# A change to a kernel

A Trainium2 kernel in raw Bass. Each change is traced through the code before it is run; then its result is given, and at the end why.

## The inputs

The reference program's inputs, by name, type and shape:

~~~text
L0_attn_x: float32 [1, 8192, 512]
L0_attn_W_q: float32 [512, 512]
L0_attn_W_k: float32 [512, 512]
L0_attn_W_v: float32 [512, 512]
L0_attn_W_o: float32 [512, 512]
L0_attn_beta_param: float32 [16]
L0_ffn_attention_mask: float32 [4, 1, 2048, 2048]
L0_ffn_position_ids: int32 [4, 2048]
L0_ffn_router_w: float32 [512, 1]
L0_ffn_router_b: float32 [1]
L0_ffn_wq: float32 [512, 512]
L0_ffn_wk: float32 [512, 512]
L0_ffn_wv: float32 [512, 512]
L0_ffn_wo: float32 [512, 512]
L0_ffn_w1: float32 [512, 2048]
L0_ffn_w2: float32 [2048, 512]
L0_ffn_ln1: float32 [512]
L0_ffn_ln2: float32 [512]
~~~

## The kernel

This version passes the check below. Parts that the changes do not touch are left out, as marked.

~~~python
from contextlib import ExitStack
import numpy as np
import concourse.bass as bass
from concourse import mybir
F32 = mybir.dt.float32
F32R = mybir.dt.float32r
BF16 = mybir.dt.bfloat16
I32 = mybir.dt.int32
U32 = mybir.dt.uint32
ALU = mybir.AluOpType
ACT = mybir.ActivationFunctionType
AX = mybir.AxisListType
def alone(eng, sem):
    eng.sem_inc(sem, 1)
P = 128
NEG = -1.0e30
MAGIC = 1597463007.0
def bc(t, n):
# ... lines 19 to 25 stand in the diff
    SEG = 64
    G = D // P
    J = P // DK
    TILES = 2
    SEGS = 4
    BT = TILES * P
    NB = T // BT
    VW = DK + 1
    SCALE = float(DK) ** -0.5
    with ExitStack() as ctx:
        def sb(name, shape, dt=F32):
            return ctx.enter_context(nc.sbuf_tensor(name, shape, dt))
        def sem(name):
            return ctx.enter_context(nc.semaphore(name))
        wq, wk, wv, wo = [(sb(f"{n}_high", [P, G, D], F32R), sb(f"{n}_low", [P, G, D], F32R))
                          for n in ("wq", "wk", "wv", "wo")]
        rw = sb("rw", [P, D])
        rb = sb("rb", [P, 1])
        ident = sb("ident", [P, P])
# ... lines 45 to 53 left out
        xn = sb("xn", [P, 2, TILES, D])
        xu = sb("xu", [P, 2, TILES, D])
        junk = sb("junk", [P, D])
        stats = sb("stats", [P, TILES, 6])
        mv = sb("mv", [P, TILES, 2])
        var = sb("var", [P, TILES])
        rstd = sb("rstd", [P, TILES])
# ... lines 61 to 80 left out
        w2 = sb("w2", [P, 2, TILES, H])
# ... lines 82 to 85 left out
        w1 = sb("w1", [P, J, G])
# ... lines 87 to 95 left out
        S = ctx.enter_context(nc.psum_tensor("S", [P, J, 512], F32))
        AB = ctx.enter_context(nc.psum_tensor("AB", [P, 2, G, 2, DK], F32))
        AM = ctx.enter_context(nc.psum_tensor("AM", [P, 512], F32))
        s_w = [sem(f"s_w{i}") for i in range(4)]
        s_wh = sem("s_wh")
        s_wl = sem("s_wl")
        s_xh = sem("s_xh")
        s_ah = sem("s_ah")
# ... lines 104 to 109 stand in the diff
        s_const = sem("s_const")
        s_beta = sem("s_beta")
        s_be = sem("s_be")
        s_dve = sem("s_dve")
        s_ln = sem("s_ln")
# ... lines 115 to 139 left out
        FIRST = (["XF1", "QT1", "KT1", "V1", "SK1", "DEN", "DNT"],
                 ["XF0", "QT0", "KT0", "V0", "SK0", "XT0", "XT1"])
# ... lines 142 to 169 left out
        def moved(eng, name, m):
            b, k = use(name, m)
# ... lines 172 to 177 stand in the diff
        raw_weights = ((QT, wq), (KT, wk), (SQT, wv), (SK, wo))
        block = ctx.enter_context(nc.Block())
        @block.sync
        def _(sp):
            sp.sem_inc(s_of, 2)
            for n in range(2):
                sp.dma_start(xin[:, n, :, :], x_t[n]).then_inc(s_x[n], 16)
            for n, d in enumerate((wqT, wkT, wvT, woT)):
                sp.dma_start(raw_weights[n][0][:, :, :, :].rearrange("p a b n -> p (a b n)")
                             .rearrange("p (c n) -> p c n", c=G),
                             d.rearrange("(c p) n -> p c n", p=P)).then_inc(s_w[n], 16)
            def shift_v(m, p):
                moved(sp, "V1", m)
                for src, dst in halves:
                    sp.dma_start(VS[dst:dst + 32, p, :, :, :], DV[src:src + 32, p, :, 1, :, :]).then_inc(s_vs[p], 16)
            def store(h, n, a, name):
                moved(sp, name, h)
# ... lines 195 to 210 stand in the diff
                half(i * 2, 0)
                half(i * 2 + 1, 1)
            half(NB - 2, 0, ln=False)
            half(NB - 1, 1, ln=False, stage1=False)
# ... lines 215 to 220 stand in the diff
            pool.dma_start(rb[:, :], router_b.broadcast_to([P, 1])).then_inc(s_rows, 16)
            pool.dma_start(bt[:, :], beta.broadcast_to([P, H])).then_inc(s_rows, 16)
# ... lines 223 to 235 left out
            pool.memset(junk[:, :], 0.0).then_inc(s_c0, 1)
# ... lines 237 to 261 left out
            def rows(n2, m, a):
                pool.wait_ge(s_t2, n2 + 2)
                pool.wait_ge(s_t1, n2 + 2)
                pool.tensor_tensor(As[:, :], T1[:, :], T2[:, :], ALU.add).then_inc(s_as, 1)
                pool.wait_ge(s_as, n2 + 2)
# ... lines 267 to 370 left out
        def _(dve):
            done = [0]
            def link(ins):
                done[0] += 1
                ins.then_inc(s_dve, 1)
                dve.wait_ge(s_dve, done[0])
# ... lines 377 to 392 left out
                        done[0] += 1
            def deviation():
# ... lines 395 to 400 stand in the diff
                ins.then_inc(s_ln, 1)
                dve.scalar_tensor_tensor(out=nmr[:, p, :], in0=mv[:, :, 0], scalar=-1.0, in1=rstd[:, :],
# ... lines 403 to 409 left out
            def low_x(m, n2, name, k):
                bank, free = got(dve, f"{name}{k}", m)
                dve.wait_ge(s_xh, n2 + (k + 1))
                dve.tensor_tensor(xnT[1][:, 2 * k:2 * k + 2, :], bank[:, :].rearrange("p (c t) -> p c t", c=2),
                                  xnT[0][:, 2 * k:2 * k + 2, :].bitcast(F32), ALU.subtract).then_inc(free, 1)
# ... lines 415 to 603 left out
        def _(pe):
# ... lines 605 to 833 left out
            half(NB - 2, PAIRS, 0, ln=False)
# ... lines 835 to 841 stand in the diff
    BIG = 65536.0
    KNEG = float(N - K + 1)
    ROUND = 12582912.0
    STEPS = [(28, 7)] + [(s, 15) for s in range(24, -1, -4)]
    PART = 16
    PARTS = NT // PART
    with ExitStack() as ctx:
        def sb(name, shape, dt=F32):
            return ctx.enter_context(nc.sbuf_tensor(name, shape, dt))
        def sem(name):
            return ctx.enter_context(nc.semaphore(name))
        onesP = sb("onesP", [P, P])
        before = sb("before", [P, P])
        oneT = sb("oneT", [P, NT])
        laneu = sb("laneu", [P, P], U32)
        lane = sb("lane", [P, P])
# ... lines 858 to 879 left out
        run = sb("run", [P, NT])
        place = sb("place", [P, NT])
# ... lines 882 to 888 stand in the diff
        pc = ctx.enter_context(nc.psum_tensor("pc", [P, 512], F32))
        pp = ctx.enter_context(nc.psum_tensor("pp", [P, 512], F32))
        pt = ctx.enter_context(nc.psum_tensor("pt", [P, 512], F32))
        pl = ctx.enter_context(nc.psum_tensor("pl", [P, 512], F32))
        s_k0 = sem("s_k0")
        s_k = sem("s_k")
# ... lines 895 to 897 left out
        s_x = sem("s_mark")
# ... lines 899 to 904 stand in the diff
            pool.iota(laneu[:, :], pattern=[[1, P]], base=0, channel_multiplier=0)
            pool.iota(baseu[:, :], pattern=[[P, NT]], base=0, channel_multiplier=0)
            pool.iota(rowu[:, :], pattern=[[0, 1]], base=0, channel_multiplier=1)
            pool.memset(onesP[:, :], 1.0)
            pool.memset(oneT[:, :], 1.0)
            for n, (s, _) in enumerate(STEPS):
                pool.memset(weight[:, n, :], float(2 ** s))
            pool.memset(before[:, :], 1.0).then_inc(s_k0, 1)
            pool.wait_ge(s_k0, 1)
# ... lines 914 to 919 stand in the diff
            def total(n, c):
# ... lines 921 to 926 left out
            for n, x in enumerate((eq, chosen)):
                pe.wait_ge(s_x, n + 1)
                pe.matmul(pp[:, 0:NT], before[:, :], x[:, :], start=True, stop=True)
                pe.matmul(pt[:, 0:NT], onesP[:, :], x[:, :], start=True, stop=True).then_inc(s_pre, 1)
# ... lines 931 to 939 stand in the diff
            def link(ins):
                done[0] += 1
                ins.then_inc(s_step, 1)
                dve.wait_ge(s_step, done[0])
            def count(src, level, op, n, out):
                dve.scalar_tensor_tensor(out=out, in0=src, scalar=level, in1=oneT[:, :], op0=op, op1=ALU.mult,
                                         accum_out=cnt[:, 0:1]).then_inc(s_cnt, 1)
                dve.wait_ge(s_tot, n + 1)
            dve.wait_ge(s_k, 1)
# ... lines 949 to 995 left out
            link(dve.tensor_tensor(at_slot[:, :, :], bc(slot[:, :], Q), bm(lane[:, 0:Q], NT), ALU.is_equal))
            dve.tensor_tensor(number[:, :, 0, :], at_slot[:, :, :], bc(basef[:, :], Q), ALU.mult)
# ... lines 998 to 1006 stand in the diff
    if guess:
        link(dve.tensor_scalar(y.bitcast(I32), v.bitcast(I32), -0.5, MAGIC, ALU.mult, ALU.add))
    for _ in range(steps):
# ... lines 1010 to 1018 stand in the diff
    Q = idx.shape[1]
    K = Q * P
    G = D // P
    J = P // DK
    CC = C // P
    FC = F // P
    HF = DK // 2
    INV = 1.0 / np.sqrt(np.float32(DK))
    freq = (np.float32(1.0) / np.float32(10000.0) ** (np.arange(0, DK, 2, dtype=np.float32) / np.float32(DK)))
    TWO_PI = 2.0 * np.pi
# ... lines 1029 to 1031 left out
    ROUND = 12582912.0
    PI = float(np.nextafter(np.float32(np.pi), np.float32(0)))
    with ExitStack() as ctx:
        def sb(name, shape, dt=F32, c=ctx):
            return c.enter_context(nc.sbuf_tensor(name, shape, dt))
        def sem(name, c=ctx):
            return c.enter_context(nc.semaphore(name))
        ident = sb("ident2", [P, P])
        xs = sb("xs", [P, Q, D])
# ... lines 1041 to 1043 left out
        cidx = sb("cidx", [P, Q], U32)
        l2 = sb("l2", [P, D])
        xs2 = sb("xs2", [P, Q, D])
        x1T = sb("x1T", [P, G, K])
        ms = sb("ms", [P, Q])
        rr = sb("rr", [P, Q])
        rt = sb("rt", [P, Q])
        mid = ctx.enter_context(ExitStack())
        qrow = xs2
# ... lines 1053 to 1069 stand in the diff
            sin = sb("sin", [P, Q, HF], c=c1)
            cos = sb("cos", [P, Q, HF], c=c1)
# ... lines 1072 to 1113 stand in the diff
            s_kh = sem("s_kh", c1)
# ... lines 1115 to 1194 stand in the diff
                def link(ins):
# ... lines 1196 to 1299 stand in the diff
                        for j in range(4):
                            h = 4 * g + j
# ... lines 1302 to 1307 stand in the diff
            qst = sb("qst", [P, H, 4, DK], F32R, c=c2_)
            mc = sb("mc", [P, 2, K], c=c2_)
# ... lines 1310 to 1360 left out
            def _(sp):
                sp.dma_start(wo[:, :, :], wo_d.rearrange("(c p) n -> p c n", p=P)).then_inc(s_w, 16)
            @block.gpsimd
            def _(pool):
                for t in range(Q):
                    if t >= 2:
                        pool.wait_ge(s_sm, (t - 1) * H + 1)
                    pool.indirect_dma_start(mc[:, t % 2, :], None, cols_dram,
                                            bass.IndirectOffsetOnAxis(ap=cidx[:, t:t + 1], axis=0))\
                        .then_inc(s_mg[t % 2], 16)
                for b in range(2):
                    pool.wait_ge(s_mg[b], 16 * (Q // 2))
# ... lines 1373 to 1435 left out
                def link(ins):
                    done[0] += 1
                    ins.then_inc(s_dv, 1)
                    dve.wait_ge(s_dv, done[0])
# ... lines 1440 to 1564 left out
                def project(t):
                    pe.wait_ge(s_otc, t + 1)
                    for g in range(G):
                        ins = pe.matmul(Wp[:, :], OnT[:, g, :], wo[:, g, :], start=g == 0, stop=g == G - 1)
                    ins.then_inc(s_wo, 1)
# ... lines 1570 to 1629 left out
def mlp(nc, rest, fin, x1T, wsel, w1_d, w2_d, idx, out):
    Q = rest.shape[1]
    D = rest.shape[2]
    F = w1_d.shape[1]
    K = Q * P
    G = D // P
    FC = F // P
    NT = 2 * P
# ... lines 1638 to 1640 left out
    PARTS = ((0, 0), (0, 1), (1, 0))
    with ExitStack() as ctx:
        def sb(name, shape, dt=F32):
            return ctx.enter_context(nc.sbuf_tensor(name, shape, dt))
        def sem(name):
            return ctx.enter_context(nc.semaphore(name))
        w1 = [sb(f"w1m{i}", [P, G, F], F32R) for i in range(2)]
        w2 = [sb(f"w2m{i}", [P, FC, D], F32R) for i in range(2)]
# ... lines 1649 to 1654 left out
        s_wd = [sem(f"s_wd{i}") for i in range(SLOTS)]
# ... lines 1656 to 1682 left out
        block = ctx.enter_context(nc.Block())
        @block.sync
        def _(sp):
            for n in range(2 * PAIRS):
                if n >= SLOTS:
                    sp.wait_ge(s_wl, n - SLOTS + 1)
                sp.dma_start(place(n), sources[n][1]).then_inc(s_wd[n % SLOTS], 16)
# ... lines 1690 to 1706 left out
            def rows(n):
                u, k = n // PAIRS, n % PAIRS
                if u == 0:
                    pe.wait_ge(s_wl, second(k) + 1)
                pe.wait_ge(s_gl, n + 1)
                if k == 0 and u >= 2:
                    pe.wait_ge(s_f, (u - 1) * QU)
                for q in range(QU):
                    for e in range(2):
                        f = 2 * k + e
                        for m, (hg, hw) in enumerate(PARTS):
                            ins = pe.matmul(yb[(u % 2) * QU + q][:, :], gT[hg][:, n % 4, e, q * P:q * P + P],
                                            w2[hw][:, f, :], start=f + m == 0, stop=f == FC - 1 and m == 2)
                ins.then_inc(s_y, 1)
# ... lines 1721 to 1749 left out
        def _(dve):
# ... lines 1751 to 1767 left out
            for n in range(U * PAIRS):
# ... lines 1769 to 1779 left out
                dve.tensor_tensor(gT[1][:, n % 4, :, :], g, gT[0][:, n % 4, :, :].bitcast(F32),
                                  ALU.subtract).then_inc(s_gl, 1)
# ... lines 1782 to 1785 left out
        def _(pool):
            for q in range(Q):
                pool.wait_ge(s_f, q + 1)
                n = P if q < Q - 1 else P - 1
                pool.indirect_dma_start(out, bass.IndirectOffsetOnAxis(ap=idx[0:n, q:q + 1], axis=0),
                                        fin[0:n, q, :], None, compute_op=ALU.add).then_inc(s_o, 16)
            pool.wait_ge(s_o, 16 * Q)
def build(nc, x, wqT, wkT, wvT, woT, beta, maskT, positions, router_w, router_b, wq, wk, wv, wo, w1, w2, ln1, ln2,
# ... lines 1794 to 1808 stand in the diff
    from concourse import mybir as _mybir
    from concourse.bass_utils import run_bass_kernel_spmd as _run
    def attn(name):
        return _np.asarray(inputs["L0_attn_" + name])
    def ffn(name):
        return _np.asarray(inputs["L0_ffn_" + name])
    arrays = {
        "x": attn("x")[0],
        "wqT": attn("W_q").T, "wkT": attn("W_k").T, "wvT": attn("W_v").T, "woT": attn("W_o").T,
        "beta": attn("beta_param")[None],
        "maskT": ffn("attention_mask")[0, 0].T, "positions": ffn("position_ids")[0][:, None],
        "router_w": ffn("router_w"), "router_b": ffn("router_b")[None],
        "wq": ffn("wq"), "wk": ffn("wk"), "wv": ffn("wv"), "wo": ffn("wo"), "w1": ffn("w1"), "w2": ffn("w2"),
        "ln1": ffn("ln1")[None], "ln2": ffn("ln2")[None],
    }
    arrays = {"in_" + k: _np.ascontiguousarray(v) for k, v in arrays.items()}
    nc = _bacc.Bacc("TRN2", target_bir_lowering=False, num_devices=1)
    args = [nc.dram_tensor(k, v.shape, _mybir.dt.from_np(v.dtype), kind="ExternalInput").ap()
            for k, v in arrays.items()]
    rows = arrays["in_x"].shape
# ... lines 1829 to 1832 left out
~~~

## The check

Each version is built for the chip and then run in the instruction-level simulator with its race detector on. The run must end, and the outputs must be finite and agree with the reference within bounds. A version can fail by a data race, a semaphore race, a deadlock, NaN or inf, wrong values, a read of memory that it has not written, or a refusal by the build. The simulator fills memory that was never written with NaN and refuses most reads of bytes that still belong to an earlier tile.

## Change 1, to the kernel above

~~~diff
--- before.py
+++ after.py
@@ -19,7 +19,7 @@
     return t.rearrange("p (m o) -> p m o", o=1).broadcast_to([t.shape[0], t.shape[1], n])
 def bm(t, m):
     return t.rearrange("p (o n) -> p o n", o=1).broadcast_to([t.shape[0], m, t.shape[1]])
-def infini_attention(nc, x, wqT, wkT, wvT, woT, beta, router_w, router_b, out, wcol):
+def infini_attention(nc, x, wqT, wkT, wvT, woT, beta, router_w, router_b, out, wcol, normed):
     T, D = x.shape
     H = beta.shape[1]
     DK = D // H
@@ -104,6 +104,7 @@
         s_xu = sem("s_xu")
         s_rows = sem("s_rows")
         s_x = [sem("s_x0"), sem("s_x1")]
+        s_xs = [sem("s_xs0"), sem("s_xs1")]
         s_alone_pe = sem("s_alone_pe")
         s_alone_dve = sem("s_alone_dve")
         s_c0 = sem("s_c0")
@@ -172,6 +173,7 @@
             eng.wait_ge(s_free[b], k + 1)
         x_t = x.rearrange("(n a p) d -> n p a d", a=TILES, p=P)
         out_t = out.rearrange("(n p) d -> n p d", p=P)
+        normed_t = normed.rearrange("(n a p) d -> n p a d", a=TILES, p=P)
         halves = [(32 * 0, 32 * 1), (32 * 2, 32 * 3)]
         PAIRS = NB // 2 - 1
         assert NB == 2 * PAIRS + 2 and PAIRS > 1
@@ -195,16 +197,23 @@
                 sp.dma_start(out_t[n], outt[:, a, :]).then_inc(s_od, 16)
                 sp.wait_ge(s_od, n * 16 + 16)
                 sp.sem_inc(s_of, 1)
+            def keep_rows(n):
+                sp.wait_ge(s_ln, n + 1)
+                sp.dma_start(normed_t[n], xn[:, n % 2, :, :]).then_inc(s_xs[n % 2], 16)
             def half(m, p, first=False, ln=True, stage1=True):
                 if ln:
                     sp.wait_ge(s_xu, m + 1)
                     sp.dma_start(xin[:, p, :, :], x_t[m + 2]).then_inc(s_x[p], 16)
+                if not first and stage1:
+                    keep_rows(m + 1)
                 if not first:
                     store(m - 1, m * 2 - 2, 0, "OUT0")
                     store(m, m * 2 - 1, 1, "OUT1")
                 if stage1:
                     shift_v(m, 1 - p)
             shift_v(None, 0)
+            keep_rows(0)
+            keep_rows(1)
             half(0, 0, first=True)
             half(1, 1)
             for i in range(1, PAIRS):
@@ -215,6 +224,8 @@
             store(NB - 1, 2 * NB - 2, 0, "OUT0")
             store(NB, 2 * NB - 1, 1, "OUT1")
             sp.wait_ge(s_od, 32 * NB)
+            for p in range(2):
+                sp.wait_ge(s_xs[p], 16 * (NB // 2))
         @block.gpsimd
         def _(pool):
             pool.dma_start(rw[:, :], router_w.rearrange("d a -> a d").broadcast_to([P, D])).then_inc(s_rows, 16)
@@ -395,6 +406,8 @@
                 link(dve.tensor_scalar(var[:, :], mv[:, :, 1], 1e-5, None, ALU.add))
                 rsqrt(dve, link, rstd[:, :], var[:, :], nwt[:, :])
             def normalise(n, p):
+                if n >= 2:
+                    dve.wait_ge(s_xs[p], 16 * (n // 2))
                 for a in range(TILES):
                     ins = dve.tensor_scalar(xn[:, p, a, :], xin[:, p, a, :], mv[:, a, 0:1], rstd[:, a:a + 1],
                                             ALU.subtract, ALU.mult)
@@ -835,7 +848,7 @@
             half(NB - 1, PAIRS, 1, ln=False, stage1=False)
             as_transposes(NB, 2 * NB - 1, 1)
             out_proj(NB, 1)
-def select_tokens(nc, w, thr, idx, K):
+def select_tokens(nc, w, thr, idx, K, weights, rows, l1, ident, inv, freq):
     NT = w.shape[1]
     N = P * NT
     Q = K // P
@@ -882,7 +895,7 @@
         away = sb("away", [P, NT])
         line = sb("line", [P, NT])
         slot = sb("slot", [P, NT])
-        at_line = sb("at_line", [P, NT, P], BF16)
+        at_line = sb("at_line", [P, 2, PART, P], BF16)
         at_slot = sb("at_slot", [P, NT, Q])
         number = sb("number", [P, NT, 2, Q], BF16)
         listed = sb("listed", [P, 2, Q])
@@ -899,6 +912,12 @@
         s_pre = sem("s_pre")
         s_line = sem("s_line")
         s_list = sem("s_list")
+        s_wd = [sem(f"s_wd2{n}") for n in range(len(weights))]
+        s_rows = sem("s_rows3")
+        s_scaled = sem("s_scaled")
+        s_high = sem("s_high")
+        s_low = sem("s_low")
+        s_diag = sem("s_diag")
         block = ctx.enter_context(nc.Block())
         @block.gpsimd
         def _(pool):
@@ -914,6 +933,36 @@
             pool.affine_select(out=before[:, :], in_=before[:, :], compare_op=ALU.is_gt, fill=0.0,
                                base=0, pattern=[[1, P]], channel_multiplier=-1).then_inc(s_k, 1)
             pool.wait_ge(s_k, 1)
+            for c in range(len(freq)):
+                pool.memset(inv[:, c:c + 1], float(freq[c]))
+            pool.memset(ident[:, :], 0.0).then_inc(s_diag, 1)
+            pool.wait_ge(s_diag, 1)
+            pool.affine_select(out=ident[:, :], in_=ident[:, :], compare_op=ALU.not_equal, fill=1.0,
+                               base=0, pattern=[[-1, P]], channel_multiplier=1)
+            for n, (raw, high, _) in enumerate(weights):
+                pool.wait_ge(s_high, n + 1)
+                pool.tensor_tensor(raw[:, :, :].bitcast(F32R).rearrange("p c n -> p (c n)"),
+                                   raw[:, :, :].rearrange("p c n -> p (c n)"),
+                                   high[:, :, :].bitcast(F32).rearrange("p c n -> p (c n)"),
+                                   ALU.subtract).then_inc(s_low, 1)
+            pool.wait_ge(s_low, len(weights))
+        @block.sync
+        def _(sp):
+            for dst, d in rows:
+                sp.dma_start(dst, d).then_inc(s_rows, 16)
+            for n, (raw, _, d) in enumerate(weights):
+                sp.dma_start(raw[:, :, :], d.rearrange("(c p) n -> p c n", p=P)).then_inc(s_wd[n], 16)
+            sp.wait_ge(s_rows, 16 * len(rows))
+        @block.scalar
+        def _(act):
+            act.wait_ge(s_rows, 16 * len(rows))
+            for n, (raw, high, _) in enumerate(weights):
+                act.wait_ge(s_wd[n], 16)
+                for c in range(raw.shape[1]):
+                    act.activation(raw[:, c, :], raw[:, c, :], ACT.Copy, scale=l1[:, c:c + 1]).then_inc(s_scaled, 1)
+                act.wait_ge(s_scaled, (n + 1) * raw.shape[1])
+                act.activation(high[:, :, :].rearrange("p c n -> p (c n)"), raw[:, :, :].rearrange("p c n -> p (c n)"),
+                               ACT.Copy).then_inc(s_high, 1)
         @block.tensor
         def _(pe):
             pe.wait_ge(s_k, 1)
@@ -931,9 +980,9 @@
             for c in range(PARTS):
                 pe.wait_ge(s_line, c + 1)
                 for j in range(c * PART, c * PART + PART):
-                    ins = pe.matmul(pl[:, 0:2 * Q], at_line[:, j, :], number[:, j, :, :].rearrange("p a q -> p (a q)"),
+                    ins = pe.matmul(pl[:, 0:2 * Q], at_line[:, c % 2, j - c * PART, :], number[:, j, :, :].rearrange("p a q -> p (a q)"),
                                     start=j == 0, stop=j == NT - 1)
-            ins.then_inc(s_list, 1)
+                ins.then_inc(s_list, 1)
         @block.vector
         def _(dve):
             done = [0]
@@ -998,9 +1047,11 @@
             dve.tensor_scalar(number[:, :, 1, :], at_slot[:, :, :], row[:, 0:1], None, ALU.mult)
             for c in range(PARTS):
                 j = slice(c * PART, c * PART + PART)
-                dve.tensor_tensor(at_line[:, j, :], bc(line[:, j], P), bm(lane[:, :], PART), ALU.is_equal)\
+                if c >= 2:
+                    dve.wait_ge(s_list, c - 1)
+                dve.tensor_tensor(at_line[:, c % 2, :, :], bc(line[:, j], P), bm(lane[:, :], PART), ALU.is_equal)\
                    .then_inc(s_line, 1)
-            dve.wait_ge(s_list, 1)
+            dve.wait_ge(s_list, PARTS)
             link(dve.tensor_copy(listed[:, :, :], pl[:, 0:2 * Q].rearrange("p (a q) -> p a q", a=2)))
             link(dve.tensor_tensor(idx[:, :], listed[:, 0, :], listed[:, 1, :], ALU.add))
 def rsqrt(dve, link, y, v, t, steps=4, guess=True):
@@ -1010,9 +1061,9 @@
         link(dve.scalar_tensor_tensor(out=t, in0=y, scalar=-0.5, in1=y, op0=ALU.mult, op1=ALU.mult))
         link(dve.tensor_tensor(t, t, v, ALU.mult))
         link(dve.scalar_tensor_tensor(out=y, in0=t, scalar=1.5, in1=y, op0=ALU.add, op1=ALU.mult))
-def feed_forward(nc, x, maskT, positions, router_w, router_b, wq_d, wk_d, wv_d, wo_d, w1_d, w2_d, ln1, ln2,
-                 thr, idx, out, cols_dram):
-    D = x.shape[1]
+def feed_forward(nc, normed, maskT, positions, router_w, router_b, wq_d, wk_d, wv_d, wo_d, w1_d, w2_d, ln1, ln2,
+                 w, thr, idx, out, cols_dram):
+    D = normed.shape[1]
     F = w1_d.shape[1]
     C = maskT.shape[0]
     H, DK = 16, 32
@@ -1053,17 +1104,25 @@
         KS = sb("KS", [P, H, K], F32R, c=mid)
         V = sb("V2", [P, Q, D], c=mid)
         with ExitStack() as c1:
-            wq = sb("wq2", [P, G, D], c=c1)
-            wk = sb("wk2", [P, G, D], c=c1)
-            wv = x1T[:, 0:2, :].rearrange("p g (a n) -> p (g a) n", n=D)
-            mrow = x1T[:, 2:4, :]
+            raw = [sb(f"wqkv{n}_low", [P, G, D], c=c1) for n in range(3)]
+            high = [sb(f"wqkv{n}_high", [P, G, D], F32R, c=c1) for n in range(3)]
+            low = [r[:, :, :].bitcast(F32R) for r in raw]
+            l1 = sb("l1", [P, G], c=c1)
             rw = sb("rw2", [P, D], c=c1)
             rb = sb("rb2", [P, 1], c=c1)
+            inv = sb("inv", [P, HF], c=c1)
+            select_tokens(nc, w, thr, idx, K,
+                          [(raw[n], high[n], d) for n, d in enumerate((wq_d, wk_d, wv_d))],
+                          [(l1[:, :], ln1.rearrange("a (c p) -> p (a c)", p=P)),
+                           (l2[:, :], ln2.broadcast_to([P, D])),
+                           (rw[:, :], router_w.rearrange("d a -> a d").broadcast_to([P, D])),
+                           (rb[:, :], router_b.broadcast_to([P, 1]))],
+                          l1, ident, inv, freq)
+            mcol = x1T[:, 0:2, :]
+            mrow = x1T[:, 2:4, :]
             pos = sb("pos", [P, Q], I32, c=c1)
             posf = sb("posf", [P, Q], c=c1)
-            l1 = sb("l1", [P, D], c=c1)
             c2 = sb("c2", [P, 2, Q], U32, c=c1)
-            inv = sb("inv", [P, HF], c=c1)
             ang = sb("ang", [P, Q * HF], c=c1)
             turn = sb("turn", [P, Q * HF], c=c1)
             angc = sb("angc", [P, Q * HF], c=c1)
@@ -1072,42 +1131,29 @@
             coss = sb("coss", [P, 2, Q, HF], c=c1)
             sins = sb("sins", [P, 2, Q, HF], c=c1)
             nsins = sb("nsins", [P, 2, Q, HF], c=c1)
-            stats = sb("stats2", [P, Q, 6], c=c1)
-            mv = sb("mv2", [P, Q, 2], c=c1)
-            var = sb("var2", [P, Q], c=c1)
-            rstd = sb("rstd2", [P, Q], c=c1)
-            rt0 = sb("rt0", [P, Q], c=c1)
             hn = sb("hn", [P, D], c=c1)
-            hnT = sb("hnT", [P, G, P], c=c1)
+            hnT = [sb(f"hnT{i}", [P, G, P], F32R, c=c1) for i in range(2)]
             qa = sb("qa", [P, D], c=c1)
-            junk = qa
             qb = sb("qb", [P, D], c=c1)
-            junk2 = sb("junk2", [P, 1], c=c1)
             krow = sb("krow", [P, D], c=c1)
             kst = sb("kst", [P, H, 4, DK], F32R, c=c1)
-            mcol = sb("mcol", [P, 2, P * 8], c=c1)
             bank = [c1.enter_context(nc.psum_tensor(f"fb{i}", [P, 512], F32)) for i in range(6)]
             tb = [c1.enter_context(nc.psum_tensor(f"ft{i}", [P, 512], F32)) for i in range(2)]
-            s_w = sem("s_w2", c1)
-            s_xg = sem("s_xg", c1)
-            s_rows = sem("s_rows2", c1)
-            s_pos = sem("s_pos", c1)
+            s_xg = [sem(f"s_xg{q}", c1) for q in range(Q)]
+            s_pos = [sem("s_pos0", c1), sem("s_pos1", c1)]
             s_ci = sem("s_ci", c1)
             s_mr = [sem("s_mr0", c1), sem("s_mr1", c1)]
             s_mt = sem("s_mt", c1)
             s_mc = sem("s_mc", c1)
             s_mw = [sem("s_mw0", c1), sem("s_mw1", c1)]
-            s_k0 = sem("s_l0", c1)
-            s_k = sem("s_l", c1)
             s_st = sem("s_st", c1)
-            s_pool = sem("s_pool", c1)
-            s_xn = sem("s_xn", c1)
             s_ms = sem("s_ms", c1)
             s_ang = sem("s_ang", c1)
             s_sin = sem("s_sin", c1)
             s_hn = sem("s_hn", c1)
             s_ht = sem("s_ht", c1)
-            s_hc = sem("s_hc", c1)
+            s_hh = sem("s_hh", c1)
+            s_hl = sem("s_hl", c1)
             s_q = sem("s_q2", c1)
             s_vc = sem("s_vc", c1)
             s_r = sem("s_r", c1)
@@ -1115,80 +1161,101 @@
             s_kl = sem("s_kl", c1)
             s_rt = sem("s_rt", c1)
             s_kt = sem("s_kt", c1)
+            FIRST = 2
+            EARLY = (slice(0, FIRST), slice(FIRST, Q))
+            MASK_FROM = 2
+            UNITS = 2 * Q
+            def unit(t, place):
+                u = (t - MASK_FROM) * 4 + place
+                return u if t >= MASK_FROM and u < UNITS else None
             block = c1.enter_context(nc.Block())
             @block.sync
             def _(sp):
-                for w_, d_ in ((wq, wq_d), (wk, wk_d), (wv, wv_d)):
-                    sp.dma_start(w_[:, :, :], d_.rearrange("(c p) n -> p c n", p=P)).then_inc(s_w, 16)
-                for r_, d_ in ((l1, ln1), (l2, ln2)):
-                    sp.dma_start(r_[:, :], d_.broadcast_to([P, D])).then_inc(s_w, 16)
-                sp.dma_start(rw[:, :], router_w.rearrange("d a -> a d").broadcast_to([P, D])).then_inc(s_w, 16)
-                sp.dma_start(rb[:, :], router_b.broadcast_to([P, 1])).then_inc(s_w, 16)
-                for t in range(Q):
-                    for hh in range(2):
-                        n = 2 * t + hh
-                        sp.wait_ge(s_mc, 2 * n + 2)
-                        dst = cols_dram.rearrange("(u c p) k -> u p c k", u=2, p=P)[hh, :, :, t * P:t * P + P]
-                        sp.dma_start(dst, mcol[:, hh, :].rearrange("p (c k) -> p c k", k=P)).then_inc(s_mw[hh], 16)
+                for u in range(UNITS):
+                    t, hh = u // 2, u % 2
+                    sp.wait_ge(s_mc, 2 * u + 2)
+                    dst = cols_dram.rearrange("(u c p) k -> u p c k", u=2, p=P)[hh, :, :, t * P:t * P + P]
+                    sp.dma_start(dst, mcol[:, hh, :].rearrange("p (c k) -> p c k", k=P)).then_inc(s_mw[hh], 16)
             @block.gpsimd
             def _(pool):
-                for q in range(Q):
-                    pool.indirect_dma_start(xs[:, q, :], None, x,
-                                            bass.IndirectOffsetOnAxis(ap=idx[:, q:q + 1], axis=0)).then_inc(s_xg, 16)
+                def rows(q):
+                    pool.indirect_dma_start(xs[:, q, :], None, normed,
+                                            bass.IndirectOffsetOnAxis(ap=idx[:, q:q + 1], axis=0)).then_inc(s_xg[q], 16)
+                def places(q):
+                    pool.indirect_dma_start(pos[:, q:q + 1], None, positions,
+                                            bass.IndirectOffsetOnAxis(ap=cidx[:, q:q + 1], axis=0))\
+                        .then_inc(s_pos[0 if q < FIRST else 1], 16)
+                for q in range(FIRST):
+                    rows(q)
                 pool.wait_ge(s_ci, 1)
-                for q in range(Q):
-                    pool.indirect_dma_start(pos[:, q:q + 1], None, positions,
-                                            bass.IndirectOffsetOnAxis(ap=cidx[:, q:q + 1], axis=0)).then_inc(s_pos, 16)
-                pool.memset(ident[:, :], 0.0)
-                for c in range(HF):
-                    pool.memset(inv[:, c:c + 1], float(freq[c]))
-                pool.memset(junk2[:, :], 0.0).then_inc(s_k0, 1)
-                pool.wait_ge(s_k0, 1)
-                pool.affine_select(out=ident[:, :], in_=ident[:, :], compare_op=ALU.not_equal, fill=1.0,
-                                   base=0, pattern=[[-1, P]], channel_multiplier=1).then_inc(s_k, 1)
-                for t in range(Q):
-                    for hh in range(2):
-                        n = 2 * t + hh
-                        if t > 0:
-                            pool.wait_ge(s_mt, 2 * (n - 2) + 2)
-                        pool.indirect_dma_start(mrow[:, hh, :], None, maskT.rearrange("c (u e) -> (c u) e", u=2),
-                                                bass.IndirectOffsetOnAxis(ap=c2[:, hh, t:t + 1], axis=0)).then_inc(s_mr[hh], 16)
+                for q in range(FIRST):
+                    places(q)
+                for q in range(FIRST, Q):
+                    rows(q)
+                for q in range(FIRST, Q):
+                    places(q)
+                for u in range(UNITS):
+                    t, hh = u // 2, u % 2
+                    if u >= 2:
+                        pool.wait_ge(s_mt, 2 * (u - 2) + 2)
+                    pool.indirect_dma_start(mrow[:, hh, :], None, maskT.rearrange("c (u e) -> (c u) e", u=2),
+                                            bass.IndirectOffsetOnAxis(ap=c2[:, hh, t:t + 1], axis=0)).then_inc(s_mr[hh], 16)
                 for hh in range(2):
                     pool.wait_ge(s_mw[hh], 16 * Q)
             def stacked(row):
                 return row.rearrange("p (h o d) -> p h o d", o=1, d=DK).broadcast_to([P, H, 2, DK])
             @block.scalar
             def _(act):
-                def masks(t):
-                    for hh in range(2):
-                        for e in range(2):
-                            n = 4 * t + 2 * hh + e
-                            act.wait_ge(s_mt, n + 1)
-                            if t > 0 and e == 0:
-                                act.wait_ge(s_mw[hh], 16 * t)
-                            act.activation(mcol[:, hh, e * 512:e * 512 + 512], tb[n % 2][:, :], ACT.Copy).then_inc(s_mc, 1)
-                for q in range(Q):
-                    act.wait_ge(s_xn, q + 1)
-                    if q > 0:
-                        act.wait_ge(s_ms, q)
-                    act.activation(junk[:, :], xs[:, q, :], ACT.Square, accum_out=ms[:, q:q + 1]).then_inc(s_ms, 1)
-                act.wait_ge(s_ang, 1)
-                act.activation(sin[:, :, :].rearrange("p q f -> p (q f)"), ang[:, :], ACT.Sin)
-                act.activation(cos[:, :, :].rearrange("p q f -> p (q f)"), angc[:, :], ACT.Sin).then_inc(s_sin, 1)
-                for t in range(Q):
+                def masks(u):
+                    if u is None:
+                        return
+                    t, hh = u // 2, u % 2
+                    for e in range(2):
+                        n = 2 * u + e
+                        act.wait_ge(s_mt, n + 1)
+                        if t > 0 and e == 0:
+                            act.wait_ge(s_mw[hh], 16 * t)
+                        act.activation(mcol[:, hh, e * 512:e * 512 + 512], tb[n % 2][:, :], ACT.Copy).then_inc(s_mc, 1)
+                def square(q):
+                    act.wait_ge(s_xg[q], 16)
+                    act.activation(V[:, Q - 1, :], xs[:, q, :], ACT.Square, accum_out=ms[:, q:q + 1]).then_inc(s_ms, 1)
+                def high_h(t):
                     act.wait_ge(s_ht, t + 1)
-                    act.activation(hnT[:, :, :], bank[0][:, :].rearrange("p (g k) -> p g k", g=G), ACT.Copy).then_inc(s_hc, 1)
-                    act.wait_ge(s_q, 3 * t + 3)
-                    act.activation(V[:, t, :], bank[3][:, :], ACT.Copy).then_inc(s_vc, 1)
-                    masks(t)
+                    act.activation(hnT[0][:, :, :], bank[0][:, :].rearrange("p (g k) -> p g k", g=G), ACT.Copy)\
+                       .then_inc(s_hh, 1)
+                def waves(n):
+                    act.wait_ge(s_ang, n + 1)
+                    f = slice(EARLY[n].start * HF, EARLY[n].stop * HF)
+                    act.activation(sin[:, EARLY[n], :].rearrange("p q f -> p (q f)"), ang[:, f], ACT.Sin)
+                    act.activation(cos[:, EARLY[n], :].rearrange("p q f -> p (q f)"), angc[:, f], ACT.Sin).then_inc(s_sin, 1)
+                def stacks(t, gs):
                     cols = slice(t * P, t * P + P)
-                    act.wait_ge(s_r, 2 * t + 2)
-                    act.activation(kst[:, :, 0:4:2, :], stacked(krow[:, :]), ACT.Copy).then_inc(s_kh, 1)
-                    for g in range(G):
+                    for g in gs:
                         act.wait_ge(s_rt, G * t + g + 1)
                         act.activation(KS[:, 4 * g:4 * g + 4, cols],
                                        bank[4 + g % 2][:, :].rearrange("p (h k) -> p h k", h=4), ACT.Copy)\
                            .then_inc(s_kt, 1)
+                for q in range(FIRST):
+                    square(q)
+                high_h(0)
+                for q in range(FIRST, Q):
+                    square(q)
+                waves(0)
+                for t in range(Q):
+                    masks(unit(t, 0))
+                    masks(unit(t, 1))
+                    act.wait_ge(s_r, 2 * t + 2)
+                    act.activation(kst[:, :, 0:4:2, :], stacked(krow[:, :]), ACT.Copy).then_inc(s_kh, 1)
+                    act.wait_ge(s_q, 3 * t + 3)
+                    act.activation(V[:, t, :], bank[3][:, :], ACT.Copy).then_inc(s_vc, 1)
+                    if t + 1 < Q:
+                        high_h(t + 1)
+                    if t == 0:
+                        waves(1)
+                    stacks(t, (0, 1))
+                    masks(unit(t, 2))
+                    stacks(t, (2, 3))
+                    masks(unit(t, 3))
             @block.vector
             def _(dve):
                 done = [0]
@@ -1196,104 +1263,123 @@
                     done[0] += 1
                     ins.then_inc(s_st, 1)
                     dve.wait_ge(s_st, done[0])
-                def angles():
-                    dve.wait_ge(s_pos, 16 * Q)
-                    dve.wait_ge(s_k, 1)
-                    link(dve.tensor_copy(posf[:, :], pos[:, :]))
-                    a3 = ang[:, :].rearrange("p (q f) -> p q f", q=Q)
-                    link(dve.tensor_tensor(a3, bc(posf[:, :], HF), bm(inv[:, :], Q), ALU.mult))
-                    link(dve.tensor_scalar(turn[:, :], ang[:, :], 1.0 / TWO_PI, None, ALU.mult))
-                    link(dve.tensor_scalar(turn[:, :], turn[:, :], ROUND, -ROUND, ALU.add, ALU.add))
+                def angles(n):
+                    q = EARLY[n]
+                    size = q.stop - q.start
+                    f = slice(q.start * HF, q.stop * HF)
+                    dve.wait_ge(s_pos[n], 16 * size)
+                    link(dve.tensor_copy(posf[:, q], pos[:, q]))
+                    a3 = ang[:, f].rearrange("p (q f) -> p q f", q=size)
+                    link(dve.tensor_tensor(a3, bc(posf[:, q], HF), bm(inv[:, :], size), ALU.mult))
+                    link(dve.tensor_scalar(turn[:, f], ang[:, f], 1.0 / TWO_PI, None, ALU.mult))
+                    link(dve.tensor_scalar(turn[:, f], turn[:, f], ROUND, -ROUND, ALU.add, ALU.add))
                     for c in (C1, C2, C3):
-                        link(dve.scalar_tensor_tensor(out=ang[:, :], in0=turn[:, :], scalar=-c, in1=ang[:, :],
+                        link(dve.scalar_tensor_tensor(out=ang[:, f], in0=turn[:, f], scalar=-c, in1=ang[:, f],
                                                       op0=ALU.mult, op1=ALU.add))
-                    link(dve.tensor_scalar(ang[:, :], ang[:, :], PI, -PI, ALU.min, ALU.max))
-                    link(dve.tensor_scalar(angc[:, :], ang[:, :], TWO_PI / 4, None, ALU.add))
-                    link(dve.tensor_scalar(turn[:, :], angc[:, :], PI, -TWO_PI, ALU.is_gt, ALU.mult))
-                    link(dve.tensor_tensor(angc[:, :], angc[:, :], turn[:, :], ALU.add))
-                    dve.tensor_scalar(angc[:, :], angc[:, :], PI, -PI, ALU.min, ALU.max).then_inc(s_ang, 1)
+                    link(dve.tensor_scalar(ang[:, f], ang[:, f], PI, -PI, ALU.min, ALU.max))
+                    link(dve.tensor_scalar(angc[:, f], ang[:, f], TWO_PI / 4, None, ALU.add))
+                    link(dve.tensor_scalar(turn[:, f], angc[:, f], PI, -TWO_PI, ALU.is_gt, ALU.mult))
+                    link(dve.tensor_tensor(angc[:, f], angc[:, f], turn[:, f], ALU.add))
+                    dve.tensor_scalar(angc[:, f], angc[:, f], PI, -PI, ALU.min, ALU.max).then_inc(s_ang, 1)
+                def turns(n):
+                    q = EARLY[n]
+                    dve.wait_ge(s_sin, n + 1)
+                    for u, scale in ((0, float(INV)), (1, 1.0)):
+                        dve.tensor_scalar(coss[:, u, q, :], cos[:, q, :], scale, None, ALU.mult)
+                        dve.tensor_scalar(sins[:, u, q, :], sin[:, q, :], scale, None, ALU.mult)
+                        link(dve.tensor_scalar(nsins[:, u, q, :], sin[:, q, :], -scale, None, ALU.mult))
+                def root(n):
+                    q = EARLY[n]
+                    dve.wait_ge(s_ms, q.stop)
+                    link(dve.tensor_scalar(ms[:, q], ms[:, q], 1.0 / D, 1e-6, ALU.mult, ALU.add))
+                    rsqrt(dve, link, rr[:, q], ms[:, q], rt[:, q])
+                def scaled(t):
+                    if t > 0:
+                        dve.wait_ge(s_ht, t)
+                    dve.tensor_scalar(hn[:, :], xs[:, t, :], rr[:, t:t + 1], None, ALU.mult).then_inc(s_hn, 1)
+                def low_h(t):
+                    dve.wait_ge(s_hh, t + 1)
+                    dve.tensor_tensor(hnT[1][:, :, :], bank[0][:, :].rearrange("p (g k) -> p g k", g=G),
+                                      hnT[0][:, :, :].bitcast(F32), ALU.subtract).then_inc(s_hl, 1)
+                def turned(t, n):
+                    dve.wait_ge(s_q, 3 * t + n + 1)
+                    dve.wait_ge(s_r, 2 * t + n)
+                    b3 = bank[1 + n][:, :].rearrange("p (h f) -> p h f", f=HF)
+                    b4 = bank[1 + n][:, :].rearrange("p (h u f) -> p h u f", u=2, f=HF)
+                    q4 = qb[:, :].rearrange("p (h u f) -> p h u f", u=2, f=HF)
+                    link(dve.tensor_tensor(qa[:, :].rearrange("p (h f) -> p h f", f=HF), b3,
+                                           bm(coss[:, n, t, :], 2 * H), ALU.mult))
+                    link(dve.tensor_tensor(q4[:, :, 0, :], b4[:, :, 1, :], bm(nsins[:, n, t, :], H), ALU.mult))
+                    link(dve.tensor_tensor(q4[:, :, 1, :], b4[:, :, 0, :], bm(sins[:, n, t, :], H), ALU.mult))
+                    dve.tensor_tensor(qrow[:, t, :] if n == 0 else krow[:, :], qa[:, :], qb[:, :],
+                                      ALU.add).then_inc(s_r, 1)
                 link(dve.tensor_scalar(cidx[:, :], idx[:, :], float(C - 1), None, ALU.min))
                 link(dve.tensor_scalar(c2[:, 0, :], cidx[:, :], 2.0, None, ALU.mult))
                 dve.tensor_scalar(c2[:, 1, :], cidx[:, :], 2.0, 1.0, ALU.mult, ALU.add).then_inc(s_ci, 1)
-                dve.wait_ge(s_xg, 16 * Q)
-                for q in range(Q):
-                    link(dve.bn_stats(stats[:, q, :], xs[:, q, :]))
-                    link(dve.bn_aggr(mv[:, q, :], stats[:, q, :]))
-                link(dve.tensor_scalar(var[:, :], mv[:, :, 1], 1e-5, None, ALU.add))
-                rsqrt(dve, link, rstd[:, :], var[:, :], rt0[:, :])
-                dve.wait_ge(s_w, 16 * 7)
-                for q in range(Q):
-                    dve.tensor_scalar(xs[:, q, :], xs[:, q, :], mv[:, q, 0:1], rstd[:, q:q + 1],
-                                      ALU.subtract, ALU.mult).then_inc(s_xn, 1)
-                angles()
-                dve.wait_ge(s_xn, Q)
-                dve.wait_ge(s_ms, Q)
-                link(dve.tensor_scalar(ms[:, :], ms[:, :], 1.0 / D, 1e-6, ALU.mult, ALU.add))
-                rsqrt(dve, link, rr[:, :], ms[:, :], rt[:, :])
-                dve.wait_ge(s_sin, 1)
-                for n, scale in ((0, float(INV)), (1, 1.0)):
-                    dve.tensor_scalar(coss[:, n, :, :], cos[:, :, :], scale, None, ALU.mult)
-                    dve.tensor_scalar(sins[:, n, :, :], sin[:, :, :], scale, None, ALU.mult)
-                    link(dve.tensor_scalar(nsins[:, n, :, :], sin[:, :, :], -scale, None, ALU.mult))
+                root(0)
+                scaled(0)
+                low_h(0)
+                angles(0)
+                turns(0)
                 for t in range(Q):
-                    if t > 0:
-                        dve.wait_ge(s_ht, t)
-                    dve.scalar_tensor_tensor(out=hn[:, :], in0=xs[:, t, :], scalar=rr[:, t:t + 1], in1=l1[:, :],
-                                             op0=ALU.mult, op1=ALU.mult).then_inc(s_hn, 1)
-                    for n in range(2):
-                        dve.wait_ge(s_q, 3 * t + n + 1)
-                        dve.wait_ge(s_r, 2 * t + n)
-                        b3 = bank[1 + n][:, :].rearrange("p (h f) -> p h f", f=HF)
-                        b4 = bank[1 + n][:, :].rearrange("p (h u f) -> p h u f", u=2, f=HF)
-                        q4 = qb[:, :].rearrange("p (h u f) -> p h u f", u=2, f=HF)
-                        link(dve.tensor_tensor(qa[:, :].rearrange("p (h f) -> p h f", f=HF), b3,
-                                               bm(coss[:, n, t, :], 2 * H), ALU.mult))
-                        link(dve.tensor_tensor(q4[:, :, 0, :], b4[:, :, 1, :], bm(nsins[:, n, t, :], H), ALU.mult))
-                        link(dve.tensor_tensor(q4[:, :, 1, :], b4[:, :, 0, :], bm(sins[:, n, t, :], H), ALU.mult))
-                        dve.tensor_tensor(qrow[:, t, :] if n == 0 else krow[:, :], qa[:, :], qb[:, :],
-                                          ALU.add).then_inc(s_r, 1)
+                    turned(t, 0)
+                    if t + 1 < Q:
+                        scaled(t + 1)
+                    turned(t, 1)
                     dve.wait_ge(s_kh, t + 1)
                     dve.wait_ge(s_r, 2 * t + 2)
                     dve.tensor_tensor(kst[:, :, 1:4:2, :], stacked(krow[:, :]), kst[:, :, 0:4:2, :].bitcast(F32),
                                       ALU.subtract).then_inc(s_kl, 1)
-                    link(dve.tensor_tensor_reduce(junk[:, :], xs[:, t, :], rw[:, :], 1.0, 0.0, ALU.mult, ALU.add,
+                    if t + 1 < Q:
+                        low_h(t + 1)
+                    if t == 0:
+                        root(1)
+                        angles(1)
+                        turns(1)
+                    link(dve.tensor_tensor_reduce(qa[:, :], xs[:, t, :], rw[:, :], 1.0, 0.0, ALU.mult, ALU.add,
                                                   wsel[:, t:t + 1]))
                 link(dve.tensor_scalar(wsel[:, :], wsel[:, :], rb[:, 0:1], None, ALU.add))
                 link(dve.tensor_scalar(above[:, :], wsel[:, :], thr[:, 0:1], None, ALU.is_gt))
                 link(dve.tensor_scalar(nab[:, :], above[:, :], -1.0, None, ALU.mult))
             @block.tensor
             def _(pe):
-                pe.wait_ge(s_k, 1)
-                pe.wait_ge(s_w, 16 * 7)
-                def masks(t):
-                    for hh in range(2):
-                        pe.wait_ge(s_mr[hh], 16 * (t + 1))
-                        for e in range(2):
-                            n = 4 * t + 2 * hh + e
-                            if n >= 2:
-                                pe.wait_ge(s_mc, n - 1)
-                            for c in range(4):
-                                o = (4 * e + c) * P
-                                ins = pe.transpose(tb[n % 2][:, c * P:c * P + P], mrow[:, hh, o:o + P], ident[:, :])
-                            ins.then_inc(s_mt, 1)
-                for t in range(Q):
+                PARTS = ((0, 0), (0, 1), (1, 0))
+                def masks(u):
+                    if u is None:
+                        return
+                    t, hh = u // 2, u % 2
+                    pe.wait_ge(s_mr[hh], 16 * (t + 1))
+                    for e in range(2):
+                        n = 2 * u + e
+                        if n >= 2:
+                            pe.wait_ge(s_mc, n - 1)
+                        for c in range(4):
+                            o = (4 * e + c) * P
+                            ins = pe.transpose(tb[n % 2][:, c * P:c * P + P], mrow[:, hh, o:o + P], ident[:, :])
+                        ins.then_inc(s_mt, 1)
+                def turn_h(t):
                     pe.wait_ge(s_hn, t + 1)
                     if t > 0:
-                        pe.wait_ge(s_hc, t)
+                        pe.wait_ge(s_hl, t)
                     for g in range(G):
                         ins = pe.transpose(bank[0][:, g * P:g * P + P], hn[:, g * P:g * P + P], ident[:, :])
                     ins.then_inc(s_ht, 1)
-                    pe.wait_ge(s_hc, t + 1)
-                    if t > 0:
-                        pe.wait_ge(s_r, 2 * t)
+                def project(t, n):
+                    if n == 0:
+                        pe.wait_ge(s_hl, t + 1)
+                    if t > 0 and n < 2:
+                        pe.wait_ge(s_r, 2 * t - 1 + n)
+                    if t > 0 and n == 2:
                         pe.wait_ge(s_vc, t)
-                    for n, w_ in enumerate((wq, wk, wv)):
+                    for m, (hx, hw) in enumerate(PARTS):
+                        w_ = low[n] if hw else high[n]
                         for c in range(G):
-                            ins = pe.matmul(bank[1 + n][:, :], hnT[:, c, :], w_[:, c, :], start=c == 0, stop=c == G - 1)
-                        ins.then_inc(s_q, 1)
-                    masks(t)
+                            ins = pe.matmul(bank[1 + n][:, :], hnT[hx][:, c, :], w_[:, c, :], start=m + c == 0,
+                                            stop=m == 2 and c == G - 1)
+                    ins.then_inc(s_q, 1)
+                def stacks(t, gs):
                     pe.wait_ge(s_kl, t + 1)
-                    for g in range(G):
+                    for g in gs:
                         n = G * t + g
                         if n >= 2:
                             pe.wait_ge(s_kt, n - 1)
@@ -1302,6 +1388,19 @@
                             ins = pe.transpose(bank[4 + g % 2][:, j * P:j * P + P],
                                                kst[:, h, :, :].rearrange("p u d -> p (u d)").bitcast(F32), ident[:, :])
                         ins.then_inc(s_rt, 1)
+                turn_h(0)
+                for t in range(Q):
+                    project(t, 0)
+                    masks(unit(t, 0))
+                    project(t, 1)
+                    masks(unit(t, 1))
+                    project(t, 2)
+                    if t + 1 < Q:
+                        turn_h(t + 1)
+                    stacks(t, (0, 1))
+                    masks(unit(t, 2))
+                    stacks(t, (2, 3))
+                    masks(unit(t, 3))
         with ExitStack() as c2_:
             wo = sb("wo2", [P, G, D], c=c2_)
             QS = sb("QS", [P, H, P], F32R, c=c2_)
@@ -1794,15 +1893,15 @@
           out):
     T = x.shape[0]
     K = T // 8
+    normed = nc.dram_tensor("normalised", [T, x.shape[1]], F32, kind="Internal").ap()
     cols_dram = nc.dram_tensor("mask_columns", [maskT.shape[0], K], F32, kind="Internal").ap()
     with ExitStack() as ctx:
         w = ctx.enter_context(nc.sbuf_tensor("w", [P, T // P], F32))
         thr = ctx.enter_context(nc.sbuf_tensor("thr", [P, 1], F32))
         idx = ctx.enter_context(nc.sbuf_tensor("idx", [P, K // P], U32))
-        infini_attention(nc, x, wqT, wkT, wvT, woT, beta, router_w, router_b, out, w)
-        select_tokens(nc, w, thr, idx, K)
-        feed_forward(nc, x, maskT, positions, router_w, router_b, wq, wk, wv, wo, w1, w2, ln1, ln2, thr, idx, out,
-                     cols_dram)
+        infini_attention(nc, x, wqT, wkT, wvT, woT, beta, router_w, router_b, out, w, normed)
+        feed_forward(nc, normed, maskT, positions, router_w, router_b, wq, wk, wv, wo, w1, w2, ln1, ln2, w, thr, idx,
+                     out, cols_dram)
 def kernel(**inputs):
     import numpy as _np
     import concourse.bacc as _bacc
~~~

### Trace

1. Hunks in order.
 - `infini_attention` gains `normed`, semaphores `s_xs[0..1]` and the DRAM view `normed_t`. SP gains `keep_rows`, and `normalise` gains a wait.
 - `select_tokens` gains weight, row, `ident` and `inv` preparation on SP, ACT and Pool. `at_line` shrinks to two slots, and `s_list` counts once per part.
 - `feed_forward` calls `select_tokens` inside `c1`. Layer norm is dropped and `normed` is gathered. Weights become high/low F32R pairs. `mcol` moves to `x1T[:, 0:2, :]`, the ACT junk becomes `V[:, Q - 1, :]`, and the loops are reordered with `FIRST`, `EARLY` and `unit`.
 - `build` adds the Internal DRAM tensor `normalised`.

2. Sizes. The old `wv` view of `x1T` needs 2K/512 = 4, so K = 1024, Q = 8, T = 8192, NT = 64 and NB = 32. D = 512, G = 4 and C = 2048.

3. Does `keep_rows` cover every batch? There are calls for 0 and 1, then m+1 for m = 1..30, which gives 2..31. Each parity has 16 DMAs, and the final wait is 16·16 = 256. `normalise(2)` waits `s_xs[0]` ≥ 16, n=3 waits `s_xs[1]` ≥ 16, and n=31 waits 240, the fifteenth DMA of parity 1. The flags `ln=False` at m = NB-2 and NB-1 fit normalising batch m+2 in half m. On that reading `keep_rows(m+1)` needs a batch normalised in half m-1. Its x load was issued in SP half m-1, and the stores behind it belong to later reuse, so no cycle shows. The DVE call sites are left out.

4. Select, `at_line`. At c=2 DVE waits `s_list` ≥ 1 before refilling slot 0, and at c=3 it waits 2. PE now increments inside the c loop, reaching 4, and DVE waits `PARTS` = 4 before reading `pl`. PE part c waits `s_line` ≥ c+1. Both directions close.

5. Weight preparation. `s_rows` reaches 64 from four DMAs, and ACT waits for 64 before using `l1`. For n=0, four scalings bring `s_scaled` to 4, ACT waits 4, then writes `high` and increments `s_high`. Pool waits `s_high` ≥ 1 and only then overwrites `raw` with the low part; the ACT read has completed. The `ident` select has no increment of its own, but later Pool subtractions are awaited through `s_low` = 3, after which the block ends. `ln1` is read with a last-dim step of 128 elements. That costs one descriptor per element in the Trainium skill's DMA rules, which is slow and not described as illegal.

6. Space in block one, bytes per partition, counting the three left-out lines as three [P, Q] tensors.
 - w, thr, idx 320; ident 512; xs, xs2, x1T and V 65536; l2 2048; KS 65536; small ones 224. Sum 134176.
 - raw and high 49152, giving 183328. l1, rw, rb and inv padded 2176, giving 185504. pos, posf and c2 128, giving 185632.
 - ang, turn, angc, sin and cos 2560; the three scaled tables 3072; hn 2048; hnT 4096; qa and qb 4096; krow 2048; kst 8192. Total 211744.
 The SBUF page of the Trainium skill leaves about 208 KiB, so it fits by about 1,100. Select adds about 15936 of printed tensors to 185504, leaving about 11.5 KB for hidden ones. PSUM is 4 banks, then 8.

7. Block one, start. Pool gathers rows 0 and 1, waits `s_ci`, gathers positions 0 and 1 (`s_pos[0]` = 32), then the rest (`s_pos[1]` = 96). The waits are 16·2 and 16·6. ACT squares 0 and 1, and DVE `root(0)` waits `s_ms` ≥ 2. `scaled(0)`, `turn_h(0)`, `high_h(0)` and `low_h(0)` follow. ACT squares 2..7 and runs `waves(0)`. DVE `turns(0)` gets `s_sin` 1.

8. Trip t=0. PE projects 0, 1 and 2, and `turn_h(1)` needs `s_hn` 2, which `scaled(1)` gives after `turned(0, 0)`. ACT waits `s_r` 2, makes kst and V, then `high_h(1)`. DVE `low_h(1)`, `root(1)` and `angles(1)` lead to `s_ang` 2, and ACT `waves(1)` gives `s_sin` 2. No cycle.

9. Middle trip t=3. Units are 4..7. PE unit 5, e=1 has n=11 and waits `s_mc` ≥ 10, which ACT supplies from units 0..4. `stacks(3, (2, 3))` starts with n=14 and waits `s_kt` ≥ 13, given by the first copy of this trip. At t=5 the last unit is 15; at t=6 and 7 `unit` is None. `s_mw` reaches 128 each, which Pool awaits.

10. Bank reuse. `project(t, 0)` waits `s_r` ≥ 2t-1, n=1 waits 2t, and n=2 waits `s_vc` ≥ t; these match the readers of banks 1, 2 and 3. Bank 0 waits `s_hl` ≥ t, and DVE waits `s_hh` before its read, so the ACT and DVE reads are ordered. `hnT[0]` is rewritten only after `s_ht` t+1, which follows the previous projections on PE, where matmuls complete in order.

11. What went with the removed square loop? It had `act.wait_ge(s_xn, q + 1)` and `if q > 0: act.wait_ge(s_ms, q)`. The first is replaced by `act.wait_ge(s_xg[q], 16)`. The second ordered successive whole-row writes of the one junk buffer. The new `square(q)` writes `V[:, Q - 1, :]` every time and waits only for the gather. Square 0 to square 1: `s_xg[1]` says nothing about square 0. Square 1 to square 2 is ordered, since `high_h(0)` waits `s_ht`, which depends on `root(0)` and `s_ms` ≥ 2. Squares 2 through 7 have no such chain: five further pairs of full 512-column writes to the same bytes with no completion wait.

12. Does the ACT queue order close it? The queue is strict FIFO, but the Trainium skill's ScalarE page has back-to-back ACTIVATEs overlapping by about 93 ns, so issue order does not show that square 0 finished. The measured same-engine hazards are reads after writes; the skill does not say a write after write can go wrong. The kernel keeps same-engine guards elsewhere, such as `dve.wait_ge(s_r, 2*t + n)` before `qa` is rewritten. The last V write at t=7 is safe, since `root(1)` waited `s_ms` ≥ 8.

13. Weighing. The counters, bank reuse and byte sum close on the printed lines. The one opened hazard is the repeated write of `V[:, Q - 1, :]` without the former `s_ms` wait, present on every schedule. Its junk values are never read, so outputs should be right; the exposure is to the race detector. The forecast is a reported write/write race there, with real doubt because in-order ACT writes may be accepted.

Verdict before the run: it fails with a data race (chance of passing: 48 in 100).

### Result

The version was refused by the build.

~~~text
ValueError: Your last dimension for in_ln1 ap.ap=[[1, 128], [128, 4]] isn't contiguous! This results in O(n) DMAs for 1 element each. Fix or silence with `dma_start(..., allow_slow_non_contiguous=True)` or `with nc.allow_non_contiguous_dma(reason=...)`, which add [1, 1] padding
  line 1903, in build: feed_forward(nc, normed, maskT, positions, router_w, router_b, wq, wk, wv, wo, w1, w2, ln1, ln2, w, thr, idx,
  line 1114, in feed_forward: select_tokens(nc, w, thr, idx, K,
  line 949, in select_tokens: @block.sync
  line 952, in _: sp.dma_start(dst, d).then_inc(s_rows, 16)
~~~

## Trying a fix

The build refuses the `ln1` load on SP. Its pattern is `[[1, 128], [128, 4]]`: 128 partitions step one element, and each takes 4 elements lying 128 apart. That follows from `ln1.rearrange("a (c p) -> p (a c)", p=P)`, newly passed to `select_tokens`; the old row broadcast was contiguous. Step 5 saw the stride but wrongly judged it only slow. This repair gives `l1` contiguous runs while the weights, scales and `hnT` agree on the contraction order. Placing input row 4p + c at partition p, chunk c does this: `l1` and the weights split as `(p c)`, and `scaled` writes `hn` grouped by c, so each transpose needs no new buffer. The other printed `rows` loads have contiguous last dimensions.

~~~diff
--- before.py
+++ after.py
@@ -952,5 +952,5 @@
                 sp.dma_start(dst, d).then_inc(s_rows, 16)
             for n, (raw, _, d) in enumerate(weights):
-                sp.dma_start(raw[:, :, :], d.rearrange("(c p) n -> p c n", p=P)).then_inc(s_wd[n], 16)
+                sp.dma_start(raw[:, :, :], d.rearrange("(p c) n -> p c n", p=P)).then_inc(s_wd[n], 16)
             sp.wait_ge(s_rows, 16 * len(rows))
         @block.scalar
@@ -1114,5 +1114,5 @@
             select_tokens(nc, w, thr, idx, K,
                           [(raw[n], high[n], d) for n, d in enumerate((wq_d, wk_d, wv_d))],
-                          [(l1[:, :], ln1.rearrange("a (c p) -> p (a c)", p=P)),
+                          [(l1[:, :], ln1.rearrange("a (p c) -> p (a c)", p=P)),
                            (l2[:, :], ln2.broadcast_to([P, D])),
                            (rw[:, :], router_w.rearrange("d a -> a d").broadcast_to([P, D])),
@@ -1297,5 +1297,7 @@
                     if t > 0:
                         dve.wait_ge(s_ht, t)
-                    dve.tensor_scalar(hn[:, :], xs[:, t, :], rr[:, t:t + 1], None, ALU.mult).then_inc(s_hn, 1)
+                    dve.tensor_scalar(hn[:, :].rearrange("p (g k) -> p g k", g=G),
+                                      xs[:, t, :].rearrange("p (k g) -> p g k", g=G),
+                                      rr[:, t:t + 1], None, ALU.mult).then_inc(s_hn, 1)
                 def low_h(t):
                     dve.wait_ge(s_hh, t + 1)
~~~

Each partition of `l1` now reads four adjacent elements, so the refusal should go. All three weights share the new order, and `hn` is read only by `turn_h`, so the products sum the same terms in another order. Counts and buffers do not change. Two faults may still be hidden: the space left to `select_tokens`, and the repeated writes of `V[:, Q - 1, :]` by `square` without a wait, which step 11 names. Chance of passing: 57 in 100.

The patched version was refused by the build.

~~~text
DOES NOT COMPILE: [INTERNAL_ERROR] [NCC_INLA001] Unhandled exception with message: === BIR verification failed ===
Reason: Instruction output is consumed by FP32r matmult I-29672 but is not rounded to FP32r
Instruction: I-28623
Opcode: DMACopy
Instruction Source: (DMACopy: I-28623)Source Kernel "kernel:"File "kernel.py",line 954
Output index: 0
Argument AP:
Access Pattern: [[2048,128],[1,2048]]
Offset: 0
Memory Location: {wqkv0_low}@SB<0,150688>(128x8192)#Internal DebugInfo: <wqkv0_low||[128, 4, 512]>
[cut]
~~~

### A second try, on top of the first

The first fault is gone: the `ln1` load builds, and a fault it hid now shows. The message, cut after its first frames, refuses a `DMACopy` of [[2048,128],[1,2048]] into `wqkv0_low`: 4 chunks of 512 per partition. `raw` is F32, filled by SP, scaled by ACT, then overwritten by Pool through an F32R bitcast; `low` is the same bytes, and FP32r matmuls read it. Reusing `raw` for `low` set this off. The low parts need F32R tensors with no unrounded writer. 24576 further bytes would exceed the roughly 1,100 free, so `raw` moves into `xs` and `xs2`, idle until selection ends and already written as F32. All three weights share the slip. The patch also restores the `s_ms` order that step 11 misses.

~~~diff
--- before.py
+++ after.py
@@ -849,5 +849,5 @@
             as_transposes(NB, 2 * NB - 1, 1)
             out_proj(NB, 1)
-def select_tokens(nc, w, thr, idx, K, weights, rows, l1, ident, inv, freq):
+def select_tokens(nc, w, thr, idx, K, weights, rows, w_low, l1, ident, inv, freq):
     NT = w.shape[1]
     N = P * NT
@@ -942,5 +942,5 @@
             for n, (raw, high, _) in enumerate(weights):
                 pool.wait_ge(s_high, n + 1)
-                pool.tensor_tensor(raw[:, :, :].bitcast(F32R).rearrange("p c n -> p (c n)"),
+                pool.tensor_tensor(w_low[n][:, :, :].rearrange("p c n -> p (c n)"),
                                    raw[:, :, :].rearrange("p c n -> p (c n)"),
                                    high[:, :, :].bitcast(F32).rearrange("p c n -> p (c n)"),
@@ -1105,7 +1105,7 @@
         V = sb("V2", [P, Q, D], c=mid)
         with ExitStack() as c1:
-            raw = [sb(f"wqkv{n}_low", [P, G, D], c=c1) for n in range(3)]
+            raw = [xs[:, 0:G, :], xs[:, G:2 * G, :], xs2[:, 0:G, :]]
             high = [sb(f"wqkv{n}_high", [P, G, D], F32R, c=c1) for n in range(3)]
-            low = [r[:, :, :].bitcast(F32R) for r in raw]
+            low = [sb(f"wqkv{n}_low", [P, G, D], F32R, c=c1) for n in range(3)]
             l1 = sb("l1", [P, G], c=c1)
             rw = sb("rw2", [P, D], c=c1)
@@ -1118,5 +1118,5 @@
                            (rw[:, :], router_w.rearrange("d a -> a d").broadcast_to([P, D])),
                            (rb[:, :], router_b.broadcast_to([P, 1]))],
-                          l1, ident, inv, freq)
+                          low, l1, ident, inv, freq)
             mcol = x1T[:, 0:2, :]
             mrow = x1T[:, 2:4, :]
@@ -1219,4 +1219,6 @@
                 def square(q):
                     act.wait_ge(s_xg[q], 16)
+                    if q > 0:
+                        act.wait_ge(s_ms, q)
                     act.activation(V[:, Q - 1, :], xs[:, q, :], ACT.Square, accum_out=ms[:, q:q + 1]).then_inc(s_ms, 1)
                 def high_h(t):
~~~

Only Pool's F32R subtraction now writes each `wqkv` low tensor, and `high` has only its F32R copy, so the verifier's complaint should end. The space total is unchanged. Pool waits for `s_low` 3 before the block ends, so the gathers into `xs` and the later writes of `xs2` follow the last reads of the raw weights. The `s_ms` wait counts earlier squares only and cannot deadlock. Numerical bounds and schedules in the left-out lines remain the risk. Chance of passing: 72 in 100.

The patched version passed the check.

The build now accepts the weight preparation and the version passes the check; it was not run on a chip. Separate low tensors cure the second fault, as the contiguous `l1` load cured the first. Nothing printed needs the same mending. No run tested the restored `s_ms` wait alone, so neither a race there nor the need for the wait is proven.

## Why change 1 failed

Two build rules decide the case. In raw Bass, as here, the builder refuses a DMA whose last dimension holds several elements lying apart unless the call, or a `with` around it, permits it. The old `ln1` row broadcast kept to it.

Behind it stood the compiler's rule, as the message puts it: an instruction's output that an FP32r matmul consumes is refused if it is not rounded to FP32r. Pool did replace the DMA's bytes by rounded ones before PE read them, yet the DMA was still refused; that the verifier goes by the location and not by the last writer is inferred. Before the change no such reader existed here: `wq2`, `wk2` and the `wv` view were F32 from load to matmul. `infini_attention` shows the accepted form, with raw weights loaded into the first tensor of each pair in `raw_weights` and separate F32R low tensors; the lines that fill the low tensors are left out.

On a chip. The build refuses this version, so no program exists and nothing reaches a chip.

The trace in hindsight. Step 5 had the right line and stride, but closed on the absence of a rule, assuming that a costly pattern would be built. The printed code gave grounds for doubt: the old loads `r_[:, :], d_.broadcast_to([P, D])` and the weight loads `"(c p) n -> p c n"` all end in a contiguous dimension, and the new call carries no permission for anything else.

The same step checked that Pool overwrites `raw` only after ACT has read it. That order holds, but the step did not ask whether one tensor may take an F32 load and also feed an FP32r matmul through a bitcast.

Steps 11 to 13 forecast a write/write race on `V[:, Q - 1, :]`. No run tests it: the build stopped the first two versions, and the patched version has the `s_ms` wait again. Even if the race were real, step 13 was wrong to call it the one opened hazard, since two refusals by the build come before any simulated race.

To carry over. When a change adds a DMA with a rearranged DRAM source, work out the step of its last dimension. If that dimension holds several elements, its step is larger than 1, and neither the call nor a `with` around it permits the pattern, expect this builder to refuse it. When a tensor feeds an FP32r matmul, list all its writers: an F32 load into the same bytes can be refused even if a rounded write follows.
